# A change to a kernel

A Trainium2 kernel in raw Bass. Each change is traced through the code before it is run; then its result is given, and at the end why.

## The inputs

From the reference program:

~~~python
kernel_name = 'mk_xattn_seq_d2_seqx_r8_d480f5'
~~~

The reference program's inputs, by name, type and shape:

~~~text
x: float32 [8, 256, 128]
ctx_1024: float32 [8, 256, 128]
fside_1x16xSxS2_0: float32 [1, 16, 256, 256]
mask_BxSxS2_bk1: bool [8, 256, 256]
mask_BxSxS2_bk0: bool [8, 256, 256]
L0_xattn_attn_2d_bias: float32 [1, 16, 256, 256]
L0_xattn_sa_wq: float32 [128, 128]
L0_xattn_sa_bq: float32 [128]
L0_xattn_sa_wk: float32 [128, 128]
L0_xattn_sa_bk: float32 [128]
L0_xattn_sa_wv: float32 [128, 128]
L0_xattn_sa_bv: float32 [128]
L0_xattn_sa_wo: float32 [128, 128]
L0_xattn_sa_bo: float32 [128]
L0_xattn_sa_g: float32 [128]
L0_xattn_sa_b: float32 [128]
L0_xattn_ca_wq: float32 [128, 128]
L0_xattn_ca_bq: float32 [128]
L0_xattn_ca_wk: float32 [128, 128]
L0_xattn_ca_bk: float32 [128]
L0_xattn_ca_wv: float32 [128, 128]
L0_xattn_ca_bv: float32 [128]
L0_xattn_ca_wo: float32 [128, 128]
L0_xattn_ca_bo: float32 [128]
L0_xattn_ca_g: float32 [128]
L0_xattn_ca_b: float32 [128]
L0_xattn_ff_w1: float32 [128, 512]
L0_xattn_ff_b1: float32 [512]
L0_xattn_ff_w2: float32 [512, 128]
L0_xattn_ff_b2: float32 [128]
L0_xattn_ff_g: float32 [128]
L0_xattn_ff_b: float32 [128]
L1_xattn_qn_w: float32 [128]
L1_xattn_qn_b: float32 [128]
L1_xattn_cn_w: float32 [128]
L1_xattn_cn_b: float32 [128]
L1_xattn_n2_w: float32 [128]
L1_xattn_n2_b: float32 [128]
L1_xattn_q_w: float32 [128, 128]
L1_xattn_kv_w: float32 [128, 256]
L1_xattn_proj_w: float32 [128, 128]
L1_xattn_proj_b: float32 [128]
L1_xattn_fc1_w: float32 [128, 512]
L1_xattn_fc1_b: float32 [512]
L1_xattn_fc2_w: float32 [512, 128]
L1_xattn_fc2_b: float32 [128]
~~~

## The kernel

This version passes the check below. Parts that the changes do not touch are left out, as marked.

~~~python
import concourse.bass as bass
from concourse import mybir
from contextlib import ExitStack
B, S, D, H, F = 8, 256, 128, 16, 512
P = 128
HD = D // H
NT = S // P
HG = 4
NG = H // HG
PARTS = 4
EPS = 1e-5
MASKED = -2.0 ** 100
SCALE = {"A": float(D) ** -0.5, "C": float(D) ** -0.5, "L": float(HD) ** -0.5}
WEIGHTS = ["Aq", "Ak", "Av", "Cq", "Ck", "Cv", "Ao", "Co", "Lq", "Lk", "Lv", "Lo"]
W_FF = {"w1": 12 * D, "w2": 12 * D + F, "fc1": 12 * D + 2 * F, "fc2": 12 * D + 3 * F}
W_COLS = 12 * D + 4 * F
COLUMN = {"Aq": 0, "Ak": 1, "Cq": 2, "Ck": 3, "b1": 4, "fc1_b": 8}
N_COLUMN = 12
VECTORS = ["Av_b", "Cv_b", "Ao_b", "Co_b", "Lo_b", "ln_A_g", "ln_A_b", "ln_C_g", "ln_C_b", "ln_F_g", "ln_F_b",
           "ln_Q_g", "ln_Q_b", "ln_K_g", "ln_K_b", "ln_N_g", "ln_N_b", "ff_b2", "fc2_b"]
LEAD_S, LEAD_M, LEAD_E = 4, 3, 2
S_BANKS, T_BANKS = 3, 2
N_SCORES, N_PROBS = 4, 3
COPY_ON_DVE = (1, 3)
STEPS = {
# ... lines 26 to 30 left out
    "L": {0: [("qk", "C", 1, 0)], 1: [("split", "C", 1, 0)], 2: [("v", "C", 1, 0)], 4: [("fin", "C", 0, 1)],
          5: [("sel", "C", 1, 0)], 6: [("oT", "C", 0, 0), ("resA", "A", 1, 0)], 7: [("sel", "C", 1, 1)],
          8: [("oproj", "C", 0, 0)], 9: [("sel", "C", 1, 2)], 10: [("sel", "C", 1, 3)], 11: [("ffT", "F", 0, 0)],
          12: [("fin", "L", -1, 0)], 13: [("ff1", "F", 0, 0)], 14: [("ff1", "F", 0, 1)]},
    "A": {0: [("ff2", "F", 0, 0)], 1: [("lnK", "K", 0, 0)], 3: [("lnQ", "Q", 0, 0)], 4: [("fin", "L", -1, 1)],
          6: [("oT", "L", -1, 0)], 7: [("lT", "L", 0, 0)], 8: [("oproj", "L", -1, 0)], 9: [("qk", "L", 0, 0)],
          10: [("split", "L", 0, 0), ("v", "L", 0, 0), ("resL", "L", 0, 0)], 12: [("fin", "A", 1, 0), ("maskL", "L", 0, 0)],
          11: [("sel", "L", 0, 0)], 13: [("sel", "L", 0, 1)], 14: [("sel", "L", 0, 2)], 15: [("sel", "L", 0, 3)]},
}
NO_PSUM = ("maskA", "maskL", "resA", "resL", "lnK", "lnQ", "split")
PREPARE = [("qk", 0), ("split", 0), ("v", 0), ("sel", 0), ("sel", 1), ("sel", 2), ("sel", 3)]
def stages(kind, i, h):
    known = isinstance(i, int)
    return [(s, j, i + d, p) for s, j, d, p in STEPS[kind].get(h, []) if not known or 0 <= i + d < B]
def number_stage_banks():
    found, before = {}, [0, 0]
    def segment(uses):
        for n, use in enumerate(uses):
            found[use] = (n % 2, before[n % 2])
            before[n % 2] += 1
    def of(kind, i):
        return [u for h in range(H) for u in stages(kind, i, h) if u[0] not in NO_PSUM]
# ... lines 53 to 57 left out
USES = number_stage_banks()
def two_layers(nc: bass.Bass, t_x, t_xT, t_c, t_cT, t_mask_a, t_mask_l, t_bias_a, t_bias_c, t_weights, t_columns,
               t_vectors, t_select, t_identity, t_out):
    f32, f32r, bf16, u8 = mybir.dt.float32, mybir.dt.float32r, mybir.dt.bfloat16, mybir.dt.uint8
    ALU, ACT = mybir.AluOpType, mybir.ActivationFunctionType
    with ExitStack() as ctx:
        def sb(name, shape, dt=f32):
            return ctx.enter_context(nc.sbuf_tensor(name, shape, dt))
        def bank(name):
            return ctx.enter_context(nc.psum_tensor(name, [P, 512], f32))
        def sem(name):
            return ctx.enter_context(nc.semaphore(name))
        bias = {"A": sb("bias_a", [P, H, NT, S]), "C": sb("bias_c", [P, H, NT, S])}
# ... lines 71 to 90 left out
        identity = sb("identity", [P, P])
# ... lines 92 to 96 left out
        residual = {j: sb(f"residual_{j}", [P, NT, D]) for j in "ACL"}
        summed = sb("summed", [P, NT, D])
        ff_out = sb("ff_out", [P, NT, D])
        normed = {k: sb(f"normed_{k}", [P, NT, D]) for k in "ACFQK"}
        stats = {k: sb(f"stats_{k}", [P, NT, 6]) for k in "ACFQKN"}
        minus_half = sb("minus_half", [P, NT])
        mean_var = {k: sb(f"mean_var_{k}", [P, NT, 2]) for k in "ACFQKN"}
        rstd = {k: sb(f"rstd_{k}", [P, NT]) for k in "ACFQKN"}
        ffT = sb("ffT", [P, S])
        hiddenT = sb("hiddenT", [P, F // P, S])
        lT = sb("lT", [P, 2, S])
        x2 = sb("x2", [P, B, NT, D])
        def vec(name):
            return vectors[:, VECTORS.index(name), :]
        def vec2(name):
            return vectors[:, VECTORS.index(name):VECTORS.index(name) + 1, :].broadcast_to([P, NT, D])
        def weight(name):
            n = WEIGHTS.index(name)
            return weights[:, n * D:(n + 1) * D]
        score_bank = [bank(f"score_bank{n}") for n in range(S_BANKS)]
        turn_bank = [bank(f"turn_bank{n}") for n in range(T_BANKS)]
        head_bank = bank("head_bank")
        stage_bank = [bank(f"stage_bank{n}") for n in range(2)]
# ... lines 120 to 131 left out
        ln_steps = {k: sem(f"ln_steps_{k}") for k in "ACFQKN"}
        ln_done = {k: sem(f"ln_done_{k}") for k in "ACFQKN"}
        mask_ready = {j: sem(f"mask_ready_{j}") for j in "AL"}
        res_ready = {j: sem(f"res_ready_{j}") for j in "AL"}
        rows_turned = sem("rows_turned")
        rows_copied = sem("rows_copied")
        hidden_ready = sem("hidden_ready")
        gelus_ready = sem("gelus_ready")
        out_ready = sem("out_ready")
        results_ready = sem("results_ready")
        constants = sem("constants")
        late_weights = sem("late_weights")
        const_steps = sem("const_steps")
        pads_ready = sem("pads_ready")
        halves_ready = sem("halves_ready")
        bias_in = {j: [sem(f"bias_in_{j}{g}") for g in range(NG)] for j in "AC"}
        load = {n: sem(f"load_{n}") for n in ("xT", "cT", "x", "c", "mask_a", "mask_l")}
        stored = sem("stored")
        LN_STEPS = {k: 3 * NT + (2 if k == "F" else 1) for k in "ACFQKN"}
        LN_PARTS = {k: 4 if k in "AN" else 3 for k in "ACFQKN"}
        def wait(eng, semaphore, value):
            if not isinstance(value, int) or value > 0:
                eng.wait_ge(semaphore, value)
        def settle(eng, value):
            if not isinstance(value, int):
                eng.nop(nofuse=True)
        OFFSET = {(s, j, p): d for kind in "CLA" for u in STEPS[kind].values() for s, j, d, p in u}
        def normalised(eng, k, b, plus=0):
            wait(eng, ln_done[k], b * LN_PARTS[k] + (3 + plus))
        def use_of(stage, job, b, part):
            if isinstance(b, int):
                return USES[(stage, job, b, part)]
            b2 = 2 + OFFSET[(stage, job, part)]
            at, first = USES[(stage, job, b2, part)]
            _, second = USES[(stage, job, b2 + 1, part)]
            return at, b * (second - first) + (first - b2 * (second - first))
        def stage_taken(eng, stage, job, b, part):
            at, before = use_of(stage, job, b, part)
            wait(eng, stage_read[at], before + 1)
        def stage_full(eng, stage, job, b, part):
            at, before = use_of(stage, job, b, part)
            wait(eng, stage_filled[at], before + 1)
            return stage_bank[at], stage_read[at]
        def stage_free(eng, stage, job, b, part):
            at, before = use_of(stage, job, b, part)
            wait(eng, stage_read[at], before)
            return stage_bank[at], stage_filled[at]
        PER = 3 * H
        def times(t, per=1, plus=0):
            i, c = t
            return i * (PER * per) + (c * per + plus)
        def copies(t, on_dve):
            i, c = t
            mine = [h for h in range(HG) if (h in COPY_ON_DVE) == on_dve]
            return i * (PER // HG * len(mine)) + (c // HG * len(mine) + sum(h <= c % HG for h in mine))
        def group(t):
            i, c = t
            return i * (PER // HG) + c // HG
        def fins_before(t):
            i, c = t
            return i * (PER // (H // 2)) + c // (H // 2)
        def later(t, n):
            return t[0], t[1] + n
        def run_jobs(eng, warm, step):
            def slot(kind, i, job, b, t0, prev, nxt):
                for h in range(H):
                    step(h, kind, i, job, b, t0, prev, nxt)
            warm("A", 0, (0, 0))
            slot("first", -1, "A", 0, (0, 0), None, ("C", 0, (0, 16)))
            slot("C", 0, "C", 0, (0, 16), ("A", (0, 0)), None)
            slot("L", 0, None, 0, None, ("C", (0, 16)), None)
            warm("A", 1, (0, 32))
            slot("A", 0, "A", 1, (0, 32), None, ("C", 1, (1, 0)))
            with eng.Fori(1, B - 1) as i:
                slot("C", i, "C", i, (i, 0), ("A", (i, -16)), ("L", i - 1, (i, 16)))
                slot("L", i, "L", i - 1, (i, 16), ("C", (i, 0)), ("A", i + 1, (i, 32)))
                slot("A", i, "A", i + 1, (i, 32), ("L", (i, 16)), ("C", i + 1, (i, 48)))
            z = B - 1
            slot("C", z, "C", z, (z, 0), ("A", (z, -16)), ("L", z - 1, (z, 16)))
            slot("L", z, "L", z - 1, (z, 16), ("C", (z, 0)), None)
            slot("A", z, None, 0, None, ("L", (z, 16)), None)
            warm("L", z, (z, 32))
            slot("L", z + 1, "L", z, (z, 32), None, None)
            slot("A", z + 1, None, 0, None, ("L", (z, 32)), None)
        def ahead(h, lead, job, b, t0, nxt):
            if job is None:
                return None
            if h + lead < H:
                return job, b, h + lead, later(t0, h + lead)
            if nxt is None:
                return None
            return nxt[0], nxt[1], h + lead - H, later(nxt[2], h + lead - H)
        def last_head(use, t0, prev):
            if use[0] != "fin":
                return None
            return later(t0, H // 2 - 1) if use[3] == 0 else later(prev[1], H - 1)
        block = ctx.enter_context(nc.Block())
        @block.sync
        def _(sp):
            for_w = weights[:, 0:6 * D]
            sp.dma_start(xT[:], t_xT[0]).then_inc(load["xT"], 16)
            sp.dma_start(for_w, t_weights[:, 0:6 * D]).then_inc(constants, 16)
            sp.dma_start(columns[:], t_columns).then_inc(constants, 16)
            sp.dma_start(probsT[:, 0, :, :, :].rearrange("p a b c -> p (a b c)"), t_select).then_inc(constants, 16)
            sp.dma_start(identity[:], t_identity).then_inc(constants, 16)
            sp.dma_start(vectors[:], t_vectors.rearrange("(a n) d -> a n d", a=1)
                         .broadcast_to([P, len(VECTORS), D])).then_inc(constants, 16)
            sp.dma_start(mask_a8[:], t_mask_a[0].rearrange("(t p) k -> p t k", p=P)).then_inc(load["mask_a"], 16)
            sp.dma_start(cT[:], t_cT[0]).then_inc(load["cT"], 16)
            for j, source in (("A", t_bias_a), ("C", t_bias_c)):
                for g in range(NG):
                    for h in range(g * HG, g * HG + HG):
                        sp.dma_start(bias[j][:, h, :, :], source[h].rearrange("(t p) k -> p t k", p=P))\
                            .then_inc(bias_in[j][g], 16)
                if j == "A":
                    sp.dma_start(x_tok[:], t_x[0].rearrange("(t p) d -> p t d", p=P)).then_inc(load["x"], 16)
                    sp.dma_start(weights[:, 6 * D:], t_weights[:, 6 * D:]).then_inc(late_weights, 16)
            def load_batch(i, more):
                if more:
                    wait(sp, split_done["C"], i * 2 + 2)
                    settle(sp, i)
                    sp.dma_start(xT[:], t_xT[i + 1]).then_inc(load["xT"], 16)
                    wait(sp, mask_ready["A"], i + 1)
                    settle(sp, i)
                    sp.dma_start(mask_a8[:], t_mask_a[i + 1].rearrange("(t p) k -> p t k", p=P))\
                        .then_inc(load["mask_a"], 16)
                    wait(sp, res_ready["A"], i + 1)
                    settle(sp, i)
                    sp.dma_start(x_tok[:], t_x[i + 1].rearrange("(t p) d -> p t d", p=P)).then_inc(load["x"], 16)
                    wait(sp, heads_ready, group((i, 0) if not isinstance(i, int) or i > 0 else (0, H)) + 1)
                    settle(sp, i)
                    sp.dma_start(cT[:], t_cT[i + 1]).then_inc(load["cT"], 16)
                wait(sp, ln_steps["K"], i * LN_STEPS["K"])
                settle(sp, i)
                sp.dma_start(c_tok[:], t_c[i].rearrange("(t p) d -> p t d", p=P)).then_inc(load["c"], 16)
                wait(sp, mask_ready["L"], i * 1)
                settle(sp, i)
                sp.dma_start(mask_l8[:], t_mask_l[i].rearrange("(t p) k -> p t k", p=P)).then_inc(load["mask_l"], 16)
            load_batch(0, True)
            with sp.Fori(1, B - 1) as i:
                load_batch(i, True)
            load_batch(B - 1, False)
            with sp.Fori(0, B) as b:
                sp.wait_ge(results_ready, b + 1)
                settle(sp, b)
                sp.dma_start(t_out[b].rearrange("(t p) d -> p t d", p=P), x2[:, b, :, :]).then_inc(stored, 16)
            sp.wait_ge(stored, B * 16)
        @block.tensor
        def _(pe):
# ... lines 281 to 299 left out
            def turn(h, t):
                out = turn_bank[h % T_BANKS]
                before = later(t, -T_BANKS)
                wait(pe, copied_dve if before[1] % HG in COPY_ON_DVE else copied_act,
                     copies(before, before[1] % HG in COPY_ON_DVE))
                wait(pe, exps_ready, times(t, NT, NT))
                for qt in range(NT):
                    for kt in range(NT):
                        last = pe.transpose(out[:, kt * S + qt * P:kt * S + (qt + 1) * P],
                                            probs[:, t[1] % N_PROBS, qt, kt * P:(kt + 1) * P], identity[:])
                last.then_inc(turned, 1)
            def weigh_values(job, g, t):
                n = g % 2
                for on_dve in (False, True):
                    wait(pe, copied_dve if on_dve else copied_act, copies(t, on_dve))
                wait(pe, heads_copied, group(t))
                for kt in range(NT):
                    for j in range(HG):
                        last = pe.matmul(head_bank[32 * j:32 * j + HD + 1, n * S:(n + 1) * S],
                                         values[job][:, kt, g * HG + j, :], probsT[:, n, j, kt, :],
                                         start=kt == 0, stop=kt == NT - 1, skip_group_check=True)
                last.then_inc(heads_ready, 1)
            def dense(use, t_fin):
# ... lines 323 to 386 left out
                        for qt in range(NT):
                            last = pe.transpose(out[:, n * S + qt * P:n * S + (qt + 1) * P], normed[k][:, qt, :],
                                                identity[:])
                elif stage == "ffT":
                    for qt in range(NT):
                        last = pe.transpose(out[:, qt * P:(qt + 1) * P], normed["C"][:, qt, :], identity[:])
                elif stage == "ff1":
                    last = hidden(out, "w1", part)
                elif stage == "ff2":
                    last = from_hidden(out, "w2")
                last.then_inc(filled, 1)
            def hidden(out, w, part):
                for n in range(2):
                    at = W_FF[w] + (2 * part + n) * P
                    last = pe.matmul(out[:, n * S:(n + 1) * S], weights[:, at:at + P], ffT[:], start=True, stop=True)
                return last
            def from_hidden(out, w):
                for qt in range(NT):
                    for c in range(F // P):
                        at = W_FF[w] + c * D
                        last = pe.matmul(out[:, qt * D:(qt + 1) * D], hiddenT[:, c, qt * P:(qt + 1) * P],
                                         weights[:, at:at + D], start=c == 0, stop=c == F // P - 1)
                return last
            def warm(job, b, t0):
                for h in range(LEAD_S):
                    scores(job, b, h, later(t0, h))
            def step(h, kind, i, job, b, t0, prev, nxt):
                far = ahead(h, LEAD_S, job, b, t0, nxt)
                if far:
                    scores(*far)
                for use in stages(kind, i, h):
                    dense(use, last_head(use, t0, prev))
                if job:
                    turn(h, later(t0, h))
                if h == 1 and prev:
                    weigh_values(prev[0], NG - 1, later(prev[1], H - 1))
                elif h % HG == 1 and h > 1 and job:
                    g = h // HG - 1
                    weigh_values(job, g, later(t0, g * HG + HG - 1))
            pe.wait_ge(constants, 5 * 16)
            pe.wait_ge(const_steps, 5)
            pe.wait_ge(pads_ready, 3)
            for stage, part in PREPARE:
                dense((stage, "A", 0, part), None)
            run_jobs(pe, warm, step)
            def turn_rows(b):
                normalised(pe, "N", b)
                wait(pe, rows_copied, b)
                for qt in range(NT):
                    last = pe.transpose(score_bank[0][:, qt * P:(qt + 1) * P], normed["A"][:, qt, :], identity[:])
                last.then_inc(rows_turned, 1)
            def feed_forward(b, more):
                wait(pe, rows_copied, b + 1)
                for n in range(2):
                    wait(pe, gelus_ready, b * 2 + (n - 1))
                    hidden(stage_bank[n], "fc1", n).then_inc(hidden_ready, 1)
                if more:
                    turn_rows(b + 1)
                wait(pe, gelus_ready, b * 2 + 2)
                wait(pe, results_ready, b)
                from_hidden(score_bank[1], "fc2").then_inc(out_ready, 1)
            turn_rows(0)
            feed_forward(0, True)
            with pe.Fori(1, B - 1) as b:
                feed_forward(b, True)
            feed_forward(B - 1, False)
        @block.vector
        def _(dve):
            def maximum(job, b, h, t):
                source = score_bank[t[1] % S_BANKS]
                least = neg_max_a if job == "A" else neg_max_cl
                if job in "AC" and isinstance(b, int) and b == 0 and h % HG == 0:
                    dve.wait_ge(bias_in[job][h // HG], HG * 16)
                if job == "L" and h == 0:
                    wait(dve, mask_ready["L"], b + 1)
                wait(dve, scores_ready, times(t, 1, 1))
                wait(dve, exps_ready, times(t, NT, NT - N_SCORES * NT))
                settle(dve, b)
                for qt in range(NT):
                    dve.tensor_tensor_reduce(
                        out=neg_scores[:, t[1] % N_SCORES, qt, :], in0=source[:, qt * S:(qt + 1) * S],
                        in1=mask_l[:, qt, :] if job == "L" else bias[job][:, h, qt, :], scale=-1.0, scalar=3.0e38,
                        op0=ALU.add, op1=ALU.min, accum_out=least[:, qt, h:h + 1]).then_inc(maxima_ready, 1)
            def copy_turned(h, t):
                n = (h // HG) % 2
                wait(dve, turned, times(t, 1, 1))
                wait(dve, heads_ready, group(t) - 1)
                dve.tensor_copy(probsT[:, n, h % HG, :, :].rearrange("p a b -> p (a b)"), turn_bank[h % T_BANKS][:])\
                    .then_inc(copied_dve, 1)
            def layer_norm(k, b, source, first=0):
                done, n = ln_steps[k], b * LN_STEPS[k] + first
                for qt in range(NT):
                    dve.bn_stats(out=stats[k][:, qt, :], in_=source(qt)).then_inc(done, 1)
                for qt in range(NT):
                    dve.wait_ge(done, n + 1 + qt)
                    settle(dve, b)
                    dve.bn_aggr(out=mean_var[k][:, qt, :], in_=stats[k][:, qt, :]).then_inc(done, 1)
                dve.wait_ge(done, n + 2 * NT)
                dve.tensor_scalar(mean_var[k][:, :, 1], mean_var[k][:, :, 1], EPS, None, ALU.add).then_inc(done, 1)
                to = normed["A"] if k == "N" else normed[k]
                for qt in range(NT):
                    dve.scalar_tensor_tensor(out=to[:, qt, :], in0=source(qt), scalar=mean_var[k][:, qt, 0:1],
                                             in1=vec(f"ln_{k}_g"), op0=ALU.subtract, op1=ALU.mult).then_inc(done, 1)
            def dense(use, t_fin):
                stage, job, b, part = use
                if stage == "fin":
# ... lines 493 to 495 left out
                    if job == "A":
                        dve.scalar_tensor_tensor(out=sums[:], in0=neg_max_a[:, :, part * H // 2:(part + 1) * H // 2],
                                                 scalar=-MASKED / 2, in1=rows[:, :, :, HD], op0=ALU.is_lt,
                                                 op1=ALU.mult).then_inc(fin_steps, 1)
                    else:
                        dve.tensor_copy(sums[:], rows[:, :, :, HD]).then_inc(fin_steps, 1)
                    dve.wait_ge(fin_steps, steps + 1)
                    dve.reciprocal(inverse[:], sums[:]).then_inc(fin_steps, 1)
# ... lines 504 to 506 left out
                    dve.tensor_tensor(to, rows[:, :, :, 0:HD], inverse[:].unsqueeze(3).broadcast_to([P, NT, H // 2, HD]),
                                      op=ALU.mult).then_inc(read, 1)
                elif stage == "oproj":
                    source, read = stage_full(dve, *use)
                    rows = source[:, 0:NT * D].rearrange("p (t d) -> p t d", t=NT)
                    if job == "L":
                        wait(dve, res_ready["L"], b + 1)
                        dve.tensor_tensor(x2[:, b, :, :], rows, residual["L"][:], op=ALU.add).then_inc(read, 1)
                    else:
                        if job == "A":
                            wait(dve, res_ready["A"], b + 1)
                        else:
                            normalised(dve, "A", b, 1)
                        dve.tensor_tensor(summed[:], rows, residual[job][:], op=ALU.add).then_inc(read, 1)
                        stage_taken(dve, *use)
                        layer_norm(job, b, lambda qt: summed[:, qt, :])
# ... lines 523 to 528 left out
                elif stage == "sel" and part % 2 == 1:
                    source, read = stage_full(dve, *use)
                    to = (q_stack if part // 2 == 0 else k_stack)[job]
                    dve.tensor_copy(to[:, 2:4, :].rearrange("p g s -> p (g s)"), source[:]).then_inc(read, 1)
                elif stage == "v" and job != "L":
                    source, read = stage_full(dve, *use)
                    dve.tensor_tensor(values[job][:, :, :, 0:HD],
                                      source[:, 0:NT * D].rearrange("p (t h c) -> p t h c", t=NT, h=H),
                                      vec2(job + "v_b").rearrange("p t (h c) -> p t h c", h=H), op=ALU.add)\
                        .then_inc(read, 1)
                elif stage == "ff2":
                    source, read = stage_full(dve, *use)
                    rows = source[:, 0:NT * D].rearrange("p (t d) -> p t d", t=NT)
                    dve.tensor_tensor(ff_out[:], rows, vec2("ff_b2"), op=ALU.add).then_inc(read, 1)
                    stage_taken(dve, *use)
                    normalised(dve, "C", b)
                    dve.scalar_tensor_tensor(out=summed[:], in0=ff_out[:], scalar=0.0, in1=normed["C"][:],
                                             op0=ALU.max, op1=ALU.add).then_inc(ln_steps["F"], 1)
                    dve.wait_ge(ln_steps["F"], b * LN_STEPS["F"] + 1)
                    wait(dve, res_ready["L"], b * 1)
                    layer_norm("F", b, lambda qt: summed[:, qt, :], 1)
# ... lines 550 to 552 left out
                elif stage == "lnK":
                    dve.wait_ge(load["c"], b * 16 + 16)
                    layer_norm("K", b, lambda qt: c_tok[:, qt, :])
            def warm(job, b, t0):
                for h in range(LEAD_M):
                    maximum(job, b, h, later(t0, h))
            def step(h, kind, i, job, b, t0, prev, nxt):
                far = ahead(h, LEAD_M, job, b, t0, nxt)
                if far:
                    maximum(*far)
                if job and h % HG in COPY_ON_DVE:
                    copy_turned(h, later(t0, h))
                for use in stages(kind, i, h):
                    dense(use, last_head(use, t0, prev))
            dve.wait_ge(constants, 5 * 16)
            dve.tensor_copy(select[:].rearrange("p a g c -> p (a g c)"),
                            probsT[:, 0, :, :, :].rearrange("p a b c -> p (a b c)")).then_inc(const_steps, 1)
            dve.tensor_copy(identity16[:], identity[:]).then_inc(const_steps, 1)
            dve.memset(head_bank[:], 0.0).then_inc(const_steps, 1)
            for job in "AC":
                at = COLUMN[job + "q"]
                dve.tensor_scalar(columns[:, at:at + 1], columns[:, at:at + 1], SCALE[job], None, ALU.mult)\
                    .then_inc(const_steps, 1)
            for stage, part in PREPARE:
                dense((stage, "A", 0, part), None)
            run_jobs(dve, warm, step)
            def norm_rows(b):
                wait(dve, rows_copied, b)
                layer_norm("N", b, lambda qt: x2[:, b, qt, :])
            def add_result(b):
                normalised(dve, "N", b, 1)
                wait(dve, out_ready, b + 1)
                dve.tensor_tensor(x2[:, b, :, :], score_bank[1][:, 0:NT * D].rearrange("p (t d) -> p t d", t=NT),
                                  residual["A"][:], op=ALU.add).then_inc(results_ready, 1)
            stage_taken(dve, "oproj", "L", B - 1, 0)
            norm_rows(0)
            norm_rows(1)
            add_result(0)
            with dve.Fori(1, B - 1) as b:
                norm_rows(b + 1)
                add_result(b)
            add_result(B - 1)
        @block.scalar
        def _(act):
            def exponentials(h, t, job):
                least = neg_max_a if job == "A" else neg_max_cl
                wait(act, turned, times(t, 1, 1 - N_PROBS))
                for qt in range(NT):
                    wait(act, maxima_ready, times(t, NT, qt + 1))
                    act.activation(probs[:, t[1] % N_PROBS, qt, :], neg_scores[:, t[1] % N_SCORES, qt, :], ACT.Exp,
                                   bias=least[:, qt, h:h + 1], scale=-1.0).then_inc(exps_ready, 1)
            def copy_turned(h, t):
                n = (h // HG) % 2
                wait(act, turned, times(t, 1, 1))
                wait(act, heads_ready, group(t) - 1)
                act.activation(probsT[:, n, h % HG, :, :].rearrange("p a b -> p (a b)"), turn_bank[h % T_BANKS][:],
                               ACT.Copy).then_inc(copied_act, 1)
            def copy_heads(t, g):
                n = g % 2
                wait(act, heads_ready, group(t) + 1)
                act.activation(headsT[:, g, :], head_bank[:, n * S:(n + 1) * S], ACT.Copy).then_inc(heads_copied, 1)
            def dense(use):
                stage, job, b, part = use
                if stage == "qk":
                    source, read = stage_full(act, *use)
                    if job == "L":
                        act.activation(qk_plain[:, 0, :], source[:, 0:S], ACT.Copy, scale=SCALE[job])
                        act.activation(qk_plain[:, 1, :], source[:, S:2 * S], ACT.Copy).then_inc(read, 1)
                    else:
                        at = COLUMN[job + "q"]
                        act.activation(qk_plain[:, 0, :], source[:, 0:S], ACT.Identity, bias=columns[:, at:at + 1],
                                       scale=SCALE[job])
                        act.activation(qk_plain[:, 1, :], source[:, S:2 * S], ACT.Identity,
                                       bias=columns[:, at + 1:at + 2]).then_inc(read, 1)
                elif stage == "sel" and part % 2 == 0:
                    source, read = stage_full(act, *use)
                    to = (q_stack if part // 2 == 0 else k_stack)[job]
                    act.activation(to[:, 0:2, :].rearrange("p g s -> p (g s)"), source[:], ACT.Copy).then_inc(read, 1)
                elif stage == "v" and job == "L":
                    source, read = stage_full(act, *use)
                    act.activation(values[job][:, :, :, 0:HD],
                                   source[:, 0:NT * D].rearrange("p (t h c) -> p t h c", t=NT, h=H), ACT.Copy)\
                        .then_inc(read, 1)
                elif stage in ("oT", "ffT"):
                    source, read = stage_full(act, *use)
                    act.activation((attendedT if stage == "oT" else ffT)[:], source[:, 0:S], ACT.Copy).then_inc(read, 1)
                elif stage == "lT":
                    source, read = stage_full(act, *use)
                    act.activation(lT[:].rearrange("p a s -> p (a s)"), source[:], ACT.Copy).then_inc(read, 1)
                elif stage == "ff1":
                    source, read = stage_full(act, *use)
                    hidden(source, part, ACT.Relu, "b1").then_inc(read, 1)
            def hidden(source, part, func, bias_name):
                for n in range(2):
                    c = 2 * part + n
                    at = COLUMN[bias_name] + c
                    last = act.activation(hiddenT[:, c, :], source[:, n * S:(n + 1) * S], func,
                                          bias=columns[:, at:at + 1])
                return last
            def warm(job, b, t0):
                for h in range(LEAD_E):
                    exponentials(h, later(t0, h), job)
            def step(h, kind, i, job, b, t0, prev, nxt):
                far = ahead(h, LEAD_E, job, b, t0, nxt)
                if far:
                    exponentials(far[2], far[3], far[0])
                if job and h % HG not in COPY_ON_DVE:
                    copy_turned(h, later(t0, h))
                if h == 2 and prev:
                    copy_heads(later(prev[1], H - 1), NG - 1)
                elif h % HG == 2 and h > 2 and job:
                    copy_heads(later(t0, (h // HG - 1) * HG), h // HG - 1)
                for use in stages(kind, i, h):
                    dense(use)
            act.wait_ge(constants, 5 * 16)
            act.wait_ge(const_steps, 5)
            for stage, part in PREPARE:
                dense((stage, "A", 0, part))
            run_jobs(act, warm, step)
            def copy_rows(b):
                wait(act, rows_turned, b + 1)
                act.activation(ffT[:], score_bank[0][:, 0:S], ACT.Copy).then_inc(rows_copied, 1)
            def gelus(b):
                for n in range(2):
                    wait(act, hidden_ready, b * 2 + (n + 1))
                    hidden(stage_bank[n], n, ACT.Gelu, "fc1_b").then_inc(gelus_ready, 1)
            copy_rows(0)
            gelus(0)
            with act.Fori(1, B) as b:
                copy_rows(b)
                gelus(b)
        @block.gpsimd
        def _(pool):
            def normalise(k, b):
                to = normed["A"] if k == "N" else normed[k]
                n = b * LN_PARTS[k]
                wait(pool, ln_steps[k], b * LN_STEPS[k] + (LN_STEPS[k] - NT))
                pool.tensor_tensor(rstd[k][:], mean_var[k][:, :, 1], minus_half[:], op=ALU.pow).then_inc(ln_done[k], 1)
                wait(pool, ln_done[k], n + 1)
                wait(pool, ln_steps[k], b * LN_STEPS[k] + LN_STEPS[k])
                pool.tensor_tensor(to[:], to[:], rstd[k][:].unsqueeze(2).broadcast_to([P, NT, D]), op=ALU.mult)\
                    .then_inc(ln_done[k], 1)
                wait(pool, ln_done[k], n + 2)
                pool.tensor_tensor(to[:], to[:], vec2(f"ln_{k}_b"), op=ALU.add).then_inc(ln_done[k], 1)
            def dense(use, t_before):
                stage, job, b, part = use
                if stage == "maskA":
                    wait(pool, load["mask_a"], b * 16 + 16)
                    if t_before:
                        wait(pool, scores_ready, times(t_before))
                    settle(pool, b)
                    pool.tensor_scalar(mask_a[:], mask_a8[:], MASKED, None, ALU.mult).then_inc(mask_ready["A"], 1)
                elif stage == "maskL":
                    wait(pool, load["mask_l"], b * 16 + 16)
                    if t_before:
                        wait(pool, maxima_ready, times(t_before, NT))
                    settle(pool, b)
                    pool.tensor_scalar(mask_l[:], mask_l8[:], MASKED, None, ALU.mult).then_inc(mask_ready["L"], 1)
                elif stage == "resA":
                    wait(pool, load["x"], b * 16 + 16)
                    wait(pool, ln_steps["A"], b * LN_STEPS["A"] - 3 * NT)
                    pool.tensor_tensor(residual["A"][:], x_tok[:], vec2("Ao_b"), op=ALU.add).then_inc(res_ready["A"], 1)
                elif stage == "oproj" and job in "AC":
                    normalise(job, b)
                    if job == "A":
                        normalised(pool, "A", b)
                        pool.tensor_tensor(residual["C"][:], normed["A"][:], vec2("Co_b"), op=ALU.add)\
                            .then_inc(ln_done["A"], 1)
                elif stage == "ff2":
                    normalise("F", b)
                elif stage in ("lnQ", "lnK"):
                    normalise(job, b)
                elif stage == "resL":
                    if not isinstance(b, int) or b > 0:
                        stage_taken(pool, "oproj", "L", b - 1, 0)
                    normalised(pool, "F", b)
                    pool.tensor_tensor(residual["L"][:], normed["F"][:], vec2("Lo_b"), op=ALU.add)\
                        .then_inc(res_ready["L"], 1)
            def step(h, kind, i, job, b, t0, prev, nxt):
                for use in stages(kind, i, h):
                    dense(use, later(prev[1], H) if prev else None)
            pool.memset(minus_half[:], -0.5).then_inc(halves_ready, 1)
            pool.wait_ge(halves_ready, 1)
            for job in "ACL":
                pool.memset(values[job][:, :, :, HD:HD + 1], 1.0).then_inc(pads_ready, 1)
            dense(("maskA", "A", 0, 0), None)
            pool.wait_ge(constants, 5 * 16)
            dense(("resA", "A", 0, 0), None)
            run_jobs(pool, lambda *_: None, step)
            def rows(b):
                normalise("N", b)
                wait(pool, results_ready, b)
                pool.tensor_tensor(residual["A"][:], x2[:, b, :, :], vec2("fc2_b"), op=ALU.add)\
                    .then_inc(ln_done["N"], 1)
            rows(0)
            with pool.Fori(1, B) as b:
                rows(b)
def selections():
    import numpy as np
    m = np.zeros((P, PARTS, NG, P), np.float32)
    for g in range(NG):
        for j in range(HG):
            for part in range(PARTS):
                for d in range(HD):
                    row, col = (g * HG + j) * HD + d, 32 * j + HD * part + d
                    m[row, part // 2, g, col] = 1.0
                    m[row, 2 + part % 2, g, col] = 1.0
    return m.reshape(P, PARTS * NG * P)
def kernel(**inputs):
# ... lines 762 to 769 left out
    def by_rows(w):
        return w.reshape(F // P, P, D).transpose(1, 0, 2).reshape(P, F)
# ... lines 772 to 790 left out
    for name in arrays:
        arrays[name] = np.ascontiguousarray(arrays[name])
        args.append(nc.dram_tensor("in_" + name, arrays[name].shape, mybir.dt.from_np(arrays[name].dtype),
                                   kind="ExternalInput").ap())
    args.append(nc.dram_tensor("out", (B, S, D), mybir.dt.float32, kind="ExternalOutput").ap())
# ... lines 796 to 799 left out
~~~

## The check

Each version is built for the chip and then run in the instruction-level simulator with its race detector on. The run must end, and the outputs must be finite and agree with the reference within bounds. A version can fail by a data race, a semaphore race, a deadlock, NaN or inf, wrong values, a read of memory that it has not written, or a refusal by the build. The simulator fills memory that was never written with NaN and refuses most reads of bytes that still belong to an earlier tile.

## Change 1, to the kernel above

~~~diff
--- before.py
+++ after.py
@@ -37,6 +37,7 @@
           10: [("split", "L", 0, 0), ("v", "L", 0, 0), ("resL", "L", 0, 0)], 12: [("fin", "A", 1, 0), ("maskL", "L", 0, 0)],
           11: [("sel", "L", 0, 0)], 13: [("sel", "L", 0, 1)], 14: [("sel", "L", 0, 2)], 15: [("sel", "L", 0, 3)]},
 }
+TICK_AT = {1: 0, 2: 1, 3: 2, 5: 3, 6: 4, 9: 5, 11: 6, 13: 7, 15: 8}
 NO_PSUM = ("maskA", "maskL", "resA", "resL", "lnK", "lnQ", "split")
 PREPARE = [("qk", 0), ("split", 0), ("v", 0), ("sel", 0), ("sel", 1), ("sel", 2), ("sel", 3)]
 def stages(kind, i, h):
@@ -103,7 +104,7 @@
         mean_var = {k: sb(f"mean_var_{k}", [P, NT, 2]) for k in "ACFQKN"}
         rstd = {k: sb(f"rstd_{k}", [P, NT]) for k in "ACFQKN"}
         ffT = sb("ffT", [P, S])
-        hiddenT = sb("hiddenT", [P, F // P, S])
+        hiddenT = sb("hiddenT", [P, 2, F // P, S])
         lT = sb("lT", [P, 2, S])
         x2 = sb("x2", [P, B, NT, D])
         def vec(name):
@@ -147,8 +148,8 @@
         bias_in = {j: [sem(f"bias_in_{j}{g}") for g in range(NG)] for j in "AC"}
         load = {n: sem(f"load_{n}") for n in ("xT", "cT", "x", "c", "mask_a", "mask_l")}
         stored = sem("stored")
-        LN_STEPS = {k: 3 * NT + (2 if k == "F" else 1) for k in "ACFQKN"}
-        LN_PARTS = {k: 4 if k in "AN" else 3 for k in "ACFQKN"}
+        LN_STEPS = {k: 3 * NT + (2 if k == "F" else 1) for k in "ACFQK"} | {"N": 4 * NT + 1}
+        LN_PARTS = {k: 4 if k == "A" else 3 for k in "ACFQK"} | {"N": 2}
         def wait(eng, semaphore, value):
             if not isinstance(value, int) or value > 0:
                 eng.wait_ge(semaphore, value)
@@ -192,7 +193,7 @@
             return i * (PER // (H // 2)) + c // (H // 2)
         def later(t, n):
             return t[0], t[1] + n
-        def run_jobs(eng, warm, step):
+        def run_jobs(eng, warm, step, tick):
             def slot(kind, i, job, b, t0, prev, nxt):
                 for h in range(H):
                     step(h, kind, i, job, b, t0, prev, nxt)
@@ -209,7 +210,10 @@
             z = B - 1
             slot("C", z, "C", z, (z, 0), ("A", (z, -16)), ("L", z - 1, (z, 16)))
             slot("L", z, "L", z - 1, (z, 16), ("C", (z, 0)), None)
-            slot("A", z, None, 0, None, ("L", (z, 16)), None)
+            for h in range(H):
+                step(h, "A", z, None, 0, None, ("L", (z, 16)), None)
+                if h in TICK_AT:
+                    tick(TICK_AT[h])
             warm("L", z, (z, 32))
             slot("L", z + 1, "L", z, (z, 32), None, None)
             slot("A", z + 1, None, 0, None, ("L", (z, 32)), None)
@@ -393,18 +397,18 @@
                 elif stage == "ff1":
                     last = hidden(out, "w1", part)
                 elif stage == "ff2":
-                    last = from_hidden(out, "w2")
+                    last = from_hidden(out, "w2", 0)
                 last.then_inc(filled, 1)
             def hidden(out, w, part):
                 for n in range(2):
                     at = W_FF[w] + (2 * part + n) * P
                     last = pe.matmul(out[:, n * S:(n + 1) * S], weights[:, at:at + P], ffT[:], start=True, stop=True)
                 return last
-            def from_hidden(out, w):
+            def from_hidden(out, w, buffer):
                 for qt in range(NT):
                     for c in range(F // P):
                         at = W_FF[w] + c * D
-                        last = pe.matmul(out[:, qt * D:(qt + 1) * D], hiddenT[:, c, qt * P:(qt + 1) * P],
+                        last = pe.matmul(out[:, qt * D:(qt + 1) * D], hiddenT[:, buffer, c, qt * P:(qt + 1) * P],
                                          weights[:, at:at + D], start=c == 0, stop=c == F // P - 1)
                 return last
             def warm(job, b, t0):
@@ -423,33 +427,36 @@
                 elif h % HG == 1 and h > 1 and job:
                     g = h // HG - 1
                     weigh_values(job, g, later(t0, g * HG + HG - 1))
+            def feed_forward(b, part):
+                if part == 0:
+                    pe.wait_ge(ln_steps["N"], (b + 1) * LN_STEPS["N"])
+                    wait(pe, rows_copied, b)
+                    for qt in range(NT):
+                        last = pe.transpose(score_bank[0][:, qt * P:(qt + 1) * P], normed["A"][:, qt, :], identity[:])
+                    last.then_inc(rows_turned, 1)
+                elif part == 1:
+                    pe.wait_ge(rows_copied, b + 1)
+                    for n in range(2):
+                        wait(pe, gelus_ready, b * 2 + (n - 1))
+                        hidden(turn_bank[n], "fc1", n).then_inc(hidden_ready, 1)
+                else:
+                    pe.wait_ge(gelus_ready, b * 2 + 2)
+                    wait(pe, results_ready, b)
+                    from_hidden(score_bank[1], "fc2", b % 2).then_inc(out_ready, 1)
+            def tick(k):
+                for part in range(3):
+                    if 0 <= k - part < B - 1:
+                        feed_forward(k - part, part)
+                if k == B:
+                    pe.wait_ge(results_ready, B - 1)
             pe.wait_ge(constants, 5 * 16)
             pe.wait_ge(const_steps, 5)
             pe.wait_ge(pads_ready, 3)
             for stage, part in PREPARE:
                 dense((stage, "A", 0, part), None)
-            run_jobs(pe, warm, step)
-            def turn_rows(b):
-                normalised(pe, "N", b)
-                wait(pe, rows_copied, b)
-                for qt in range(NT):
-                    last = pe.transpose(score_bank[0][:, qt * P:(qt + 1) * P], normed["A"][:, qt, :], identity[:])
-                last.then_inc(rows_turned, 1)
-            def feed_forward(b, more):
-                wait(pe, rows_copied, b + 1)
-                for n in range(2):
-                    wait(pe, gelus_ready, b * 2 + (n - 1))
-                    hidden(stage_bank[n], "fc1", n).then_inc(hidden_ready, 1)
-                if more:
-                    turn_rows(b + 1)
-                wait(pe, gelus_ready, b * 2 + 2)
-                wait(pe, results_ready, b)
-                from_hidden(score_bank[1], "fc2").then_inc(out_ready, 1)
-            turn_rows(0)
-            feed_forward(0, True)
-            with pe.Fori(1, B - 1) as b:
-                feed_forward(b, True)
-            feed_forward(B - 1, False)
+            run_jobs(pe, warm, step, tick)
+            for b in range(3):
+                feed_forward(B - 1, b)
         @block.vector
         def _(dve):
             def maximum(job, b, h, t):
@@ -564,6 +571,28 @@
                     copy_turned(h, later(t0, h))
                 for use in stages(kind, i, h):
                     dense(use, last_head(use, t0, prev))
+            def norm_rows(b):
+                stage_taken(dve, "oproj", "L", b, 0)
+                wait(dve, rows_turned, b)
+                layer_norm("N", b, lambda qt: x2[:, b, qt, :])
+                dve.wait_ge(ln_done["N"], b * LN_PARTS["N"] + 1)
+                for qt in range(NT):
+                    dve.wait_ge(ln_steps["N"], b * LN_STEPS["N"] + (2 * NT + 2 + qt))
+                    dve.scalar_tensor_tensor(out=normed["A"][:, qt, :], in0=normed["A"][:, qt, :],
+                                             scalar=rstd["N"][:, qt:qt + 1], in1=vec("ln_N_b"), op0=ALU.mult,
+                                             op1=ALU.add).then_inc(ln_steps["N"], 1)
+            def add_result(b):
+                dve.wait_ge(ln_done["N"], b * LN_PARTS["N"] + 2)
+                dve.wait_ge(out_ready, b + 1)
+                dve.tensor_tensor(x2[:, b, :, :], score_bank[1][:, 0:NT * D].rearrange("p (t d) -> p t d", t=NT),
+                                  x2[:, b, :, :], op=ALU.add).then_inc(results_ready, 1)
+            def tick(k):
+                if k == 0:
+                    norm_rows(0)
+                if k + 1 < B - 1:
+                    norm_rows(k + 1)
+                if 0 <= k - 2 < B - 1:
+                    add_result(k - 2)
             dve.wait_ge(constants, 5 * 16)
             dve.tensor_copy(select[:].rearrange("p a g c -> p (a g c)"),
                             probsT[:, 0, :, :, :].rearrange("p a b c -> p (a b c)")).then_inc(const_steps, 1)
@@ -575,22 +604,8 @@
                     .then_inc(const_steps, 1)
             for stage, part in PREPARE:
                 dense((stage, "A", 0, part), None)
-            run_jobs(dve, warm, step)
-            def norm_rows(b):
-                wait(dve, rows_copied, b)
-                layer_norm("N", b, lambda qt: x2[:, b, qt, :])
-            def add_result(b):
-                normalised(dve, "N", b, 1)
-                wait(dve, out_ready, b + 1)
-                dve.tensor_tensor(x2[:, b, :, :], score_bank[1][:, 0:NT * D].rearrange("p (t d) -> p t d", t=NT),
-                                  residual["A"][:], op=ALU.add).then_inc(results_ready, 1)
-            stage_taken(dve, "oproj", "L", B - 1, 0)
-            norm_rows(0)
-            norm_rows(1)
-            add_result(0)
-            with dve.Fori(1, B - 1) as b:
-                norm_rows(b + 1)
-                add_result(b)
+            run_jobs(dve, warm, step, tick)
+            norm_rows(B - 1)
             add_result(B - 1)
         @block.scalar
         def _(act):
@@ -641,12 +656,12 @@
                     act.activation(lT[:].rearrange("p a s -> p (a s)"), source[:], ACT.Copy).then_inc(read, 1)
                 elif stage == "ff1":
                     source, read = stage_full(act, *use)
-                    hidden(source, part, ACT.Relu, "b1").then_inc(read, 1)
-            def hidden(source, part, func, bias_name):
+                    hidden(source, part, ACT.Relu, "b1", 0).then_inc(read, 1)
+            def hidden(source, part, func, bias_name, buffer):
                 for n in range(2):
                     c = 2 * part + n
                     at = COLUMN[bias_name] + c
-                    last = act.activation(hiddenT[:, c, :], source[:, n * S:(n + 1) * S], func,
+                    last = act.activation(hiddenT[:, buffer, c, :], source[:, n * S:(n + 1) * S], func,
                                           bias=columns[:, at:at + 1])
                 return last
             def warm(job, b, t0):
@@ -664,28 +679,33 @@
                     copy_heads(later(t0, (h // HG - 1) * HG), h // HG - 1)
                 for use in stages(kind, i, h):
                     dense(use)
+            def copy_rows(b):
+                act.wait_ge(rows_turned, b + 1)
+                wait(act, hidden_ready, b * 2)
+                act.activation(ffT[:], score_bank[0][:, 0:S], ACT.Copy).then_inc(rows_copied, 1)
+            def gelus(b):
+                if b == 0:
+                    stage_full(act, "ff2", "F", B - 1, 0)
+                wait(act, out_ready, b - 1)
+                for n in range(2):
+                    act.wait_ge(hidden_ready, b * 2 + (n + 1))
+                    hidden(turn_bank[n], n, ACT.Gelu, "fc1_b", b % 2).then_inc(gelus_ready, 1)
+            def tick(k):
+                if k < B - 1:
+                    copy_rows(k)
+                if 0 <= k - 1 < B - 1:
+                    gelus(k - 1)
             act.wait_ge(constants, 5 * 16)
             act.wait_ge(const_steps, 5)
             for stage, part in PREPARE:
                 dense((stage, "A", 0, part))
-            run_jobs(act, warm, step)
-            def copy_rows(b):
-                wait(act, rows_turned, b + 1)
-                act.activation(ffT[:], score_bank[0][:, 0:S], ACT.Copy).then_inc(rows_copied, 1)
-            def gelus(b):
-                for n in range(2):
-                    wait(act, hidden_ready, b * 2 + (n + 1))
-                    hidden(stage_bank[n], n, ACT.Gelu, "fc1_b").then_inc(gelus_ready, 1)
-            copy_rows(0)
-            gelus(0)
-            with act.Fori(1, B) as b:
-                copy_rows(b)
-                gelus(b)
+            run_jobs(act, warm, step, tick)
+            copy_rows(B - 1)
+            gelus(B - 1)
         @block.gpsimd
         def _(pool):
             def normalise(k, b):
-                to = normed["A"] if k == "N" else normed[k]
-                n = b * LN_PARTS[k]
+                to, n = normed[k], b * LN_PARTS[k]
                 wait(pool, ln_steps[k], b * LN_STEPS[k] + (LN_STEPS[k] - NT))
                 pool.tensor_tensor(rstd[k][:], mean_var[k][:, :, 1], minus_half[:], op=ALU.pow).then_inc(ln_done[k], 1)
                 wait(pool, ln_done[k], n + 1)
@@ -733,20 +753,24 @@
                     dense(use, later(prev[1], H) if prev else None)
             pool.memset(minus_half[:], -0.5).then_inc(halves_ready, 1)
             pool.wait_ge(halves_ready, 1)
+            def rows(b):
+                pool.wait_ge(ln_steps["N"], b * LN_STEPS["N"] + (2 * NT + 1))
+                pool.tensor_tensor(rstd["N"][:], mean_var["N"][:, :, 1], minus_half[:], op=ALU.pow)\
+                    .then_inc(ln_done["N"], 1)
+                pool.wait_ge(ln_steps["N"], b * LN_STEPS["N"] + (3 * NT + 1))
+                pool.tensor_tensor(x2[:, b, :, :], x2[:, b, :, :], vec2("fc2_b"), op=ALU.add).then_inc(ln_done["N"], 1)
+            def tick(k):
+                if k == 0:
+                    rows(0)
+                if k + 1 < B - 1:
+                    rows(k + 1)
             for job in "ACL":
                 pool.memset(values[job][:, :, :, HD:HD + 1], 1.0).then_inc(pads_ready, 1)
             dense(("maskA", "A", 0, 0), None)
             pool.wait_ge(constants, 5 * 16)
             dense(("resA", "A", 0, 0), None)
-            run_jobs(pool, lambda *_: None, step)
-            def rows(b):
-                normalise("N", b)
-                wait(pool, results_ready, b)
-                pool.tensor_tensor(residual["A"][:], x2[:, b, :, :], vec2("fc2_b"), op=ALU.add)\
-                    .then_inc(ln_done["N"], 1)
-            rows(0)
-            with pool.Fori(1, B) as b:
-                rows(b)
+            run_jobs(pool, lambda *_: None, step, tick)
+            rows(B - 1)
 def selections():
     import numpy as np
     m = np.zeros((P, PARTS, NG, P), np.float32)
~~~

### Trace

1. The hunks in order.
 - `TICK_AT`: nine head indices mapped to k = 0..8.
 - `hiddenT`: becomes `[P, 2, F // P, S]`, from 4 KiB to 8 KiB per partition.
 - `LN_STEPS["N"]` = 4*2+1 = 9; `LN_PARTS["N"]` = 2; the other keys keep their values.
 - `run_jobs`: new argument `tick`; slot "A" of z = 7 is opened out, with ticks after steps 1,2,3,5,6,9,11,13,15.
 - Tensor: `from_hidden` takes a buffer. `feed_forward(b, part)` uses `score_bank[0]`, `turn_bank[n]` and `score_bank[1]`. The tail handles only b = 7.
 - Vector: `norm_rows` finishes the normalisation itself; `add_result` adds into `x2`.
 - Scalar: `hidden` takes a buffer; `copy_rows` and `gelus` gain waits.
 - GpSimd: `normalise` loses its N case; `rows` does the pow and adds `fc2_b` into `x2`.

2. Counts on `ln_steps["N"]` for b = 0. `layer_norm` gives 2 stats (1,2), 2 aggr (3,4), the EPS add (5) and two subtract-multiply operations (6,7). The two new operations give 8 and 9, so the total of 9 equals the constant. GpSimd's pow waits for 2*NT+1 = 5, after the EPS add. Its `x2` update waits for 3*NT+1 = 7, after both normalising reads of `x2[:, b]`. The tensor engine waits for (b+1)*9. At b = 3 these are 32, 34 and 36; at b = 7 they are 68, 70 and 72.

3. Could the new in-place `normed["A"]` operation read stale data? It waits for `b * 9 + (2*NT+2+qt)`, which is 6 for qt 0 and 7 for qt 1: exactly the producer of that slice. `rstd["N"]` is covered by `ln_done["N"] >= 2b+1`, the pow's increment. The Trainium skill's VectorE page says a same-engine read-after-write needs a semaphore, and one stands here. The value is (x-mean)*g*rstd + ln_N_b, the same formula as before.

4. Reuse across batches. `mean_var["N"]` of b+1 is written after Vector waited for the pow of b. `rstd["N"]` of b+1 is written at `ln_steps` >= 9(b+1)+5, beyond the 9(b+1) reached by both readers. `normed["A"]` is overwritten after `wait(dve, rows_turned, b)`, so the transposes of b-1 are complete. Its first overwrite, in tick 0, must follow GpSimd's `residual["C"]` read for b = 7: Vector's own C `oproj`, at head 8 of slot "L", ran `normalised(dve, "A", b, 1)`, count 4b+4, which is that read's increment.

5. Is `x2[:, b]` written before `norm_rows(b)`? It waits on `stage_taken(dve, "oproj", "L", b, 0)`. In slot "A" of z = 7, `oproj L` is b = 6 at head 8, and `norm_rows(6)` is in tick 5 at head 9, so the wait is met by an earlier instruction. Smaller b were done in earlier slots. `norm_rows(7)` follows the last slot, whose head 8 holds `oproj L` for 7. The body of `number_stage_banks` is partly left out; the keys used are of the kind `resL` and the old tail used.

6. `x2` afterwards: GpSimd adds `fc2_b`, the second increment, count 2b+2. `add_result(b)` waits for that and for `out_ready >= b+1`, then adds `score_bank[1]` in place. It has one PSUM input and fp32 SBUF output, which is legal. SP stores after `results_ready >= b+1`, and nothing writes that slice later. GpSimd's new operands all lie in SBUF.

7. `score_bank[0]` and `[1]` entering the ticks. Slot "L" of z was given `nxt` None, so no scores are issued ahead. The last maxima precede `norm_rows(0)` on Vector's strict FIFO queue, and the tensor engine waits for `ln_steps["N"] >= 9`. In use, bank 0 is rewritten after `rows_copied >= b` and bank 1 after `results_ready >= b`. Leaving, tick 8 waits for `results_ready >= 7`, and part 1 of b = 6 waited for `rows_copied >= 7`. The warm scores at (7,32..35) therefore meet no reader.

8. `turn_bank`: the last turned heads of slot "L" are 14 (Scalar copies, bank 0) and 15 (Vector copies, bank 1). Can `hidden(turn_bank[n])` at tick 1 overtake them? At head 1, `weigh_values` waits for both copy semaphores before tick 0. In the ticks, bank n is rewritten after `gelus_ready >= 2b+n-1`: for b = 3, 5 and 6, the gelus of b = 2 on banks 0 and 1. Part 2 of b = 6 waits for 14, so the final slot's `turn` is also clear of these reads. After it, part 1 of b = 7 waits for `rows_copied >= 8`, reached behind Scalar's copies; Vector's precede its `norm_rows(7)`.

9. `ffT`: `copy_rows(0)` overwrites the text consumed by `ff1` of batch 7. Scalar itself did `stage_full` for both `ff1` parts at heads 13 and 14 of slot "L", so those matmuls are complete. For later b, `hidden_ready >= 2b` says that both fc1 matmuls of b-1 have finished.

10. `hiddenT`: buffer 0 is read by `ff2` of 7 at head 0. `gelus(0)` first waits for `stage_full(act, "ff2", "F", B - 1, 0)`. Buffer 1 is fresh at b = 1. At b = 2 `out_ready >= 1` means fc2 of 0 is done; at b = 7 `out_ready >= 6` means fc2 of 5 is done, the last reader of buffer 1. In slots z+1 the indices i+d = 8 are filtered out, so no `ff1` or `ffT` returns. fc2 reads `b % 2`, the gelus' own index.

11. Is there a cycle? Tick 0: Vector norm 0, GpSimd pow 0, tensor transposes 0, Scalar copy 0; Vector norm 1 needs `rows_turned >= 1`. Tick 1: tensor part 0 of b = 1 needs 18 and `rows_copied` 1, both from tick 0. Then part 1 of b = 0 gives `hidden_ready` 2, which `copy_rows(1)` requires, then gelus 0. Tick 2: tensor needs 27 from Vector's tick 1, `rows_copied` 2 and `gelus_ready` 2, and fc2 of 0 follows; Vector adds result 0.

12. Middle tick 5, head 9: Vector's `norm_rows(6)` needs `rows_turned` 6, from tensor part 0 of b = 5 in the same tick. That needs 54 from Vector's tick 4 and `rows_copied` 5 from Scalar's tick 4. `add_result(3)` needs fc2 of 3, part 2 of that tensor tick, which needs `gelus(3)` from Scalar's tick 4. Tick 7: fc1 of 6, fc2 of 5, gelus 6. Tick 8: fc2 of 6 needs `gelus_ready` 14; Vector adds 6; the tensor engine then passes `results_ready >= 7`. No wait points to a later tick or head, so the inserted steps keep the base order.

13. Do the slot's own stages suffer? `copy_heads` at head 2 precedes tick 1 on Scalar, and `fin L` of 6 comes at head 4. The feed-forward no longer touches `stage_bank`, so its counts stand. The tensor `dense` is partly left out; its printed parts read `normed["C"]` and a `normed[k]` whose selector is unseen.

14. The removed blocks carried `normalised(pe, "N", b)`, replaced by `ln_steps`; the `results_ready` guard for `residual["A"]`, no longer needed because that buffer is unused here; and Vector's `rows_copied` guard, replaced by `rows_turned`. All four `run_jobs` calls pass `tick`. The SBUF total cannot be formed from the printed lines, and growth is 4 KiB.

15. Weighed together, every new reuse has an ordering wait and the tick chain advances. The riskiest access is `gelus(0)` overwriting `hiddenT` buffer 0 under `ff2` of batch 7; the `stage_full(act, "ff2", ...)` line closes it. What remains is the left-out lines: the space total and the stage table. The forecast is a pass.

Verdict before the run: it passes the check (chance of passing: 88 in 100).

### Result

The version passed the check.

## Why change 1 passed

A near version failed with a data race:

~~~text
RaceCondition: Single-core race (core 0)
READ(x2) without proper synchronization with prior op WRITE(x2) which is DVE instruction #2283, but this READ is only synchronized with DVE instructions through #2281.
Prior Instruction I-4586 : DVE TensorTensor wait:S[res_ready_L]>=7 out=[dt.float32@x2_set+1536:[[2048, 128], [1, 256]]] in=[dt.float32@stage_bank1_set:[[512, 128], [1, 256]], dt.float32@residual_L_set:[[256, 128], [1, 256]]] op=AluOpType.add  update:S[stage_read1]++1
Current Instruction I-4588 : DVE BNStats wait:S[rows_turned]>=6 out=[dt.float32@stats_N_set:[[12, 128], [1, 6]]] in=[dt.float32@x2_set+1536:[[2048, 128], [1, 128]]]  update:S[ln_steps_N]++1
~~~

From that version to this one:

~~~diff
--- before.py
+++ after.py
@@ -573,6 +573,5 @@
                     dense(use, last_head(use, t0, prev))
             def norm_rows(b):
-                if b == B - 1:
-                    stage_taken(dve, "oproj", "L", b, 0)
+                stage_taken(dve, "oproj", "L", b, 0)
                 wait(dve, rows_turned, b)
                 layer_norm("N", b, lambda qt: x2[:, b, qt, :])
~~~

The place most easily broken is Vector's read of `x2` straight after Vector wrote it. In slot "A" of z = 7, `oproj L` of b = 6 writes `x2[:, 6]` at head 8. `TICK_AT` puts tick 5 at head 9, where `norm_rows(6)` starts `bn_stats` on that slice. With `job` and `nxt` None, and no other Vector stage at heads 8 and 9, nothing between them waits for the write.

The line that holds is `stage_taken(dve, "oproj", "L", b, 0)`. It waits for the `stage_read` increment that the adding `tensor_tensor` itself carries.

The near version ran that wait only for `b == B - 1`. Its message names I-4586, the write at `x2_set+1536` (1536/256 = 6) with `update:S[stage_read1]++1`, and I-4588, BNStats on the same offset, waiting only for `S[rows_turned]>=6`. That count comes from the transposes of batches 0 to 5 and says nothing of this write.

The rule: a same-engine read after write with no explicit drain between needs a completion wait. The message enforces it, and the Trainium skill's VectorE page states it for consecutive operations. The old kernel took one `stage_taken` for `B - 1` after all jobs, before any `norm_rows`.

On a chip. No chip run of this version is shown, and a pass in the simulator leaves that open.

The trace in hindsight. The forecast was right. Step 5 decided it: it named the `oproj L` write of b = 6 at head 8, `norm_rows(6)` in tick 5 at head 9, and the wait between them. It did not say that queue order alone would fail there, and step 15 ranked `gelus(0)` as riskier. The counts recompute: 9 steps per batch, 54 for b = 5, `gelus_ready` 14, `out_ready` 6. Steps 5 and 13 touched left-out lines (`number_stage_banks`, `dense`) and step 14 left the SBUF total open; the pass settles those doubts for the build and the simulator.

To carry over. When a tail phase is moved in between the jobs that feed it, check for each batch, above all the one produced just before the new read, that a wait or an explicit drain that covers the producing instruction's completion stands before that read, even on the same Vector queue.
